# The edge-sum stage: its block, index and edge loads issued from the Scalar queue, with the last loop turn unrolled

A Trainium2 kernel in raw Bass, reviewed for correctness before it was run.

## The reference

~~~python
import numpy as np
import jax
import jax.numpy as jnp
def _softmax(x, axis=-1):
    return jax.nn.softmax(x, axis=axis)
def _gelu(x):
    return jax.nn.gelu(x, approximate=True)
def _silu(x):
    return jax.nn.silu(x)
def _sigmoid(x):
    return jax.nn.sigmoid(x)
def _layernorm(x, axis=-1, eps=1e-05):
    m = jnp.mean(x, axis=axis, keepdims=True)
    v = jnp.var(x, axis=axis, keepdims=True)
    return (x - m) / jnp.sqrt(v + eps)
def _scatter_add(tgt, idx, src, axis=0):
    return tgt.at[idx].add(src)
def _segment_sum(src, seg, n):
    return jax.ops.segment_sum(src, seg, n)
kernel_name = 'mk_gnn_preln_d4_gnn_r8_3beef2'
def setup_inputs(seed: int=0):
    np.random.seed(seed)
    _w = jnp.asarray
    def _rec_inputs():
        import jax
        import jax.numpy as jnp
        _gk = jax.random.key(seed)
        x = -0.0005121 + 1.001 * jax.random.normal(jax.random.fold_in(_gk, 1), (6250, 64), jnp.float32)
        src = jax.random.randint(jax.random.fold_in(_gk, 2), (200000,), 0, 6250, jnp.int32)
        dst = jax.random.randint(jax.random.fold_in(_gk, 3), (200000,), 0, 6250, jnp.int32)
        _o = jnp.argsort(dst, stable=True)
        src = src[_o]
        dst = dst[_o]
        edge_attr_16 = 0.000254156 + 0.999948 * jax.random.normal(jax.random.fold_in(_gk, 11), (200000, 16), jnp.float32)
        edge_attr_64 = -6.74381e-05 + 0.999835 * jax.random.normal(jax.random.fold_in(_gk, 12), (200000, 64), jnp.float32)
        return (x, src, dst, edge_attr_16, edge_attr_64)
    x, src, dst, edge_attr_16, edge_attr_64 = _rec_inputs()
    def _L0_gnn_setup():
        import jax, jax.numpy as jnp
        import numpy as np
        N, E = (6250, 100000)
        NODE_DIM, EDGE_DIM, HEADS = (64, 16, 4)
        C = NODE_DIM // HEADS
        NEG_SLOPE = 0.2
        BN_EPS = 1e-05
        key = jax.random.key(seed)
        ks = jax.random.split(key, 12)
        glorot = lambda k, shape: jax.random.normal(k, shape, jnp.float32) * np.sqrt(2.0 / (shape[0] + shape[-1]))
        return {'x': jax.random.normal(ks[0], (N, NODE_DIM), jnp.float32), 'edge_index': jax.random.randint(ks[1], (2, E), 0, N, jnp.int32), 'edge_attr': jax.random.normal(ks[2], (E, EDGE_DIM), jnp.float32), 'W_l': glorot(ks[3], (NODE_DIM, HEADS * C)), 'b_l': jnp.zeros((HEADS * C,), jnp.float32), 'W_r': glorot(ks[4], (NODE_DIM, HEADS * C)), 'b_r': jnp.zeros((HEADS * C,), jnp.float32), 'W_e': glorot(ks[5], (EDGE_DIM, HEADS * C)), 'att': glorot(ks[6], (HEADS, C)), 'bias': jnp.zeros((HEADS * C,), jnp.float32), 'gamma': jnp.ones((NODE_DIM,), jnp.float32), 'beta': jnp.zeros((NODE_DIM,), jnp.float32)}
    _L0_gnn_all = _L0_gnn_setup()
    _L0_gnn_in = {k: v for k, v in _L0_gnn_all.items() if k in ('W_l', 'b_l', 'W_r', 'b_r', 'W_e', 'att', 'bias', 'gamma', 'beta')}
    del _L0_gnn_all
    def _L1_gnn_setup():
        import jax, jax.numpy as jnp
        import numpy as np
        N_NODES = 12500
        N_EDGES = 200000
        IN_DIM = 64
        OUT_DIM = 64
        T_STEPS = 4
        W_SCALE = 0.01
        key = jax.random.key(seed)
        k0, k1, k2, k3, k4, k5 = jax.random.split(key, 6)
        Xv = jax.random.normal(k0, (N_NODES, IN_DIM), dtype=jnp.float32)
        edge_index = jax.random.randint(k1, (2, N_EDGES), 0, N_NODES, dtype=jnp.int64)
        W1 = jax.random.normal(k2, (OUT_DIM, IN_DIM), dtype=jnp.float32) * W_SCALE
        W2 = jax.random.normal(k3, (OUT_DIM, OUT_DIM), dtype=jnp.float32) * W_SCALE
        W3 = jax.random.normal(k4, (OUT_DIM, OUT_DIM), dtype=jnp.float32) * W_SCALE
        W4 = jax.random.normal(k5, (OUT_DIM, 1), dtype=jnp.float32) * W_SCALE
        return {'Xv': Xv, 'edge_index': edge_index, 'W1': W1, 'W2': W2, 'W3': W3, 'W4': W4}
    _L1_gnn_all = _L1_gnn_setup()
    _L1_gnn_in = {k: v for k, v in _L1_gnn_all.items() if k in ('W1', 'W2', 'W3', 'W4')}
    del _L1_gnn_all
    def _L2_gnn_setup():
        import jax, jax.numpy as jnp
        import numpy as np
        N_NODES = 6250
        N_EDGES = 156250
        D_NODE = 64
        D_EDGE = 64
        M_OUT = 64
        U_OUT = 64
        key = jax.random.key(seed)
        k1, k2, k3, k4, k5, k6 = jax.random.split(key, 6)
        H = jax.random.normal(k1, (N_NODES, D_NODE), dtype=jnp.float32)
        Xe = jax.random.normal(k2, (N_EDGES, D_EDGE), dtype=jnp.float32)
        id_Xe = jax.random.randint(k3, (2, N_EDGES), 0, N_NODES, dtype=jnp.int64)
        M_W = jax.random.normal(k4, (M_OUT, D_NODE + D_EDGE), dtype=jnp.float32) * 0.05
        M_b = jnp.zeros((M_OUT,), dtype=jnp.float32)
        U_W = jax.random.normal(k5, (U_OUT, D_NODE + M_OUT), dtype=jnp.float32) * 0.05
        U_b = jnp.zeros((U_OUT,), dtype=jnp.float32)
        return {'H': H, 'Xe': Xe, 'id_Xe': id_Xe, 'M_W': M_W, 'M_b': M_b, 'U_W': U_W, 'U_b': U_b}
    _L2_gnn_all = _L2_gnn_setup()
    _L2_gnn_in = {k: v for k, v in _L2_gnn_all.items() if k in ('M_W', 'M_b', 'U_W', 'U_b')}
    del _L2_gnn_all
    def _L3_gnn_setup():
        import jax, jax.numpy as jnp
        import numpy as np
        N_NODES = 12500
        N_EDGES = 200000
        D_IN = 64
        D_OUT = 64
        K_HOPS = 2
        key = jax.random.key(seed)
        k1, k2, k3, k4 = jax.random.split(key, 4)
        x = jax.random.normal(k1, (N_NODES, D_IN), dtype=jnp.float32)
        W = jax.random.normal(k2, (D_OUT, D_IN), dtype=jnp.float32) * (1.0 / np.sqrt(D_IN))
        b = jax.random.normal(k3, (D_OUT,), dtype=jnp.float32) * 0.01
        edge_index = jax.random.randint(k4, (2, N_EDGES), 0, N_NODES, dtype=jnp.int64)
        return {'x': x, 'W': W, 'b': b, 'edge_index': edge_index}
    _L3_gnn_all = _L3_gnn_setup()
    _L3_gnn_in = {k: v for k, v in _L3_gnn_all.items() if k in ('W', 'b')}
    del _L3_gnn_all
    return {'x': x, 'src': src, 'dst': dst, 'edge_attr_16': edge_attr_16, 'edge_attr_64': edge_attr_64, 'L0_gnn_W_l': _L0_gnn_in['W_l'], 'L0_gnn_b_l': _L0_gnn_in['b_l'], 'L0_gnn_W_r': _L0_gnn_in['W_r'], 'L0_gnn_b_r': _L0_gnn_in['b_r'], 'L0_gnn_W_e': _L0_gnn_in['W_e'], 'L0_gnn_att': _L0_gnn_in['att'], 'L0_gnn_bias': _L0_gnn_in['bias'], 'L0_gnn_gamma': _L0_gnn_in['gamma'], 'L0_gnn_beta': _L0_gnn_in['beta'], 'L1_gnn_W1': _L1_gnn_in['W1'], 'L1_gnn_W2': _L1_gnn_in['W2'], 'L1_gnn_W3': _L1_gnn_in['W3'], 'L1_gnn_W4': _L1_gnn_in['W4'], 'L2_gnn_M_W': _L2_gnn_in['M_W'], 'L2_gnn_M_b': _L2_gnn_in['M_b'], 'L2_gnn_U_W': _L2_gnn_in['U_W'], 'L2_gnn_U_b': _L2_gnn_in['U_b'], 'L3_gnn_W': _L3_gnn_in['W'], 'L3_gnn_b': _L3_gnn_in['b']}
def reference(x, src, dst, edge_attr_16, edge_attr_64, L0_gnn_W_l, L0_gnn_b_l, L0_gnn_W_r, L0_gnn_b_r, L0_gnn_W_e, L0_gnn_att, L0_gnn_bias, L0_gnn_gamma, L0_gnn_beta, L1_gnn_W1, L1_gnn_W2, L1_gnn_W3, L1_gnn_W4, L2_gnn_M_W, L2_gnn_M_b, L2_gnn_U_W, L2_gnn_U_b, L3_gnn_W, L3_gnn_b):
    import jax
    import jax.numpy as jnp
    def _L0_gnn_ref(x, edge_index, edge_attr, W_l, b_l, W_r, b_r, W_e, att, bias, gamma, beta):
        import jax, jax.numpy as jnp
        import numpy as np
        N, E = (6250, 100000)
        NODE_DIM, EDGE_DIM, HEADS = (64, 16, 4)
        C = NODE_DIM // HEADS
        NEG_SLOPE = 0.2
        BN_EPS = 1e-05
        src, dst = (edge_index[0], edge_index[1])
        n = x.shape[0]
        xl = (x @ W_l + b_l).reshape(n, HEADS, C)
        xr = (x @ W_r + b_r).reshape(n, HEADS, C)
        e = (edge_attr @ W_e).reshape(-1, HEADS, C)
        g = jax.nn.leaky_relu(xl[src] + xr[dst] + e, NEG_SLOPE)
        logits = jnp.einsum('ehc,hc->eh', g, att)
        amax = jax.ops.segment_max(logits, dst, num_segments=n)
        ex = jnp.exp(logits - amax[dst])
        denom = jax.ops.segment_sum(ex, dst, num_segments=n)
        alpha = ex / (denom[dst] + 1e-16)
        msg = xl[src] * alpha[..., None]
        out = jax.ops.segment_sum(msg, dst, num_segments=n).reshape(n, HEADS * C) + bias
        mean = out.mean(axis=0)
        var = out.var(axis=0)
        out = (out - mean) * jax.lax.rsqrt(var + BN_EPS) * gamma + beta
        return jax.nn.gelu(out + x, approximate=False)
    def _L1_gnn_ref(Xv, edge_index, W1, W2, W3, W4):
        import jax, jax.numpy as jnp
        import numpy as np
        N_NODES = 12500
        N_EDGES = 200000
        IN_DIM = 64
        OUT_DIM = 64
        T_STEPS = 4
        W_SCALE = 0.01
        n = Xv.shape[0]
        row = edge_index[0]
        col = edge_index[1]
        deg = jax.ops.segment_sum(jnp.ones(row.shape, Xv.dtype), row, num_segments=n)
        w4 = W4[:, 0]
        v3 = deg[:, None] * jax.nn.relu(w4)[None, :] @ W3.T
        base = Xv @ W1.T + v3
        emb = jnp.zeros((n, W1.shape[0]), Xv.dtype)
        for _ in range(T_STEPS):
            neigh = jax.ops.segment_sum(emb[col], row, num_segments=n)
            emb = jax.nn.relu(base + neigh @ W2.T)
        return emb
    def _L2_gnn_ref(H, Xe, id_Xe, M_W, M_b, U_W, U_b):
        import jax, jax.numpy as jnp
        import numpy as np
        N_NODES = 6250
        N_EDGES = 156250
        D_NODE = 64
        D_EDGE = 64
        M_OUT = 64
        U_OUT = 64
        features = H[id_Xe[0]]
        M_in = jnp.concatenate([features, Xe], axis=1)
        Y = jax.nn.relu(M_in @ M_W.T + M_b)
        Z = jax.ops.segment_sum(Y, id_Xe[1], num_segments=H.shape[0])
        U_in = jnp.concatenate([H, Z], axis=1)
        H_next = jax.nn.relu(U_in @ U_W.T + U_b)
        return H_next
    def _L3_gnn_ref(x, W, b, edge_index):
        import jax, jax.numpy as jnp
        import numpy as np
        N_NODES = 12500
        N_EDGES = 200000
        D_IN = 64
        D_OUT = 64
        K_HOPS = 2
        n = x.shape[0]
        self_loops = jnp.arange(n, dtype=edge_index.dtype)
        row = jnp.concatenate([edge_index[0], self_loops])
        col = jnp.concatenate([edge_index[1], self_loops])
        ones = jnp.ones(row.shape[0], dtype=x.dtype)
        deg = jax.ops.segment_sum(ones, col, num_segments=n)
        deg_inv_sqrt = jnp.where(deg > 0, jax.lax.rsqrt(deg), 0.0).astype(x.dtype)
        norm = deg_inv_sqrt[row] * deg_inv_sqrt[col]
        h = x
        for _ in range(K_HOPS):
            h = jax.ops.segment_sum(norm[:, None] * h[row], col, num_segments=n)
        out = h @ W.T + b
        return jax.nn.relu(out)
    edge_index = jnp.stack([src, dst])
    h = jnp.maximum(_layernorm(x, axis=-1), 0.0)
    x = x + _L0_gnn_ref(h, edge_index, edge_attr_16, L0_gnn_W_l, L0_gnn_b_l, L0_gnn_W_r, L0_gnn_b_r, L0_gnn_W_e, L0_gnn_att, L0_gnn_bias, L0_gnn_gamma, L0_gnn_beta)
    h = jnp.maximum(_layernorm(x, axis=-1), 0.0)
    x = x + _L1_gnn_ref(h, edge_index, L1_gnn_W1, L1_gnn_W2, L1_gnn_W3, L1_gnn_W4)
    h = jnp.maximum(_layernorm(x, axis=-1), 0.0)
    x = x + _L2_gnn_ref(h, edge_attr_64, edge_index, L2_gnn_M_W, L2_gnn_M_b, L2_gnn_U_W, L2_gnn_U_b)
    h = jnp.maximum(_layernorm(x, axis=-1), 0.0)
    x = x + _L3_gnn_ref(h, L3_gnn_W, L3_gnn_b, edge_index)
    return x
_drawn_inputs = setup_inputs
def setup_inputs(seed=0):
    import zlib
    import numpy as np
    out = dict(_drawn_inputs(seed))
    spreads = {'L0_gnn_b_l': (0.0, 0.8),
     'L0_gnn_b_r': (0.0, 0.8),
     'L0_gnn_bias': (0.0, 2.0),
     'L0_gnn_gamma': (1.0, 0.2),
     'L0_gnn_beta': (0.0, 0.1),
     'L2_gnn_M_b': (0.0, 0.1),
     'L2_gnn_U_b': (0.0, 0.287)}
    factors = {'L1_gnn_W4': 3.681, 'L3_gnn_b': 31.124}
    for name, (base, spread) in spreads.items():
        noise = np.random.default_rng([zlib.crc32(name.encode()), seed]).standard_normal(out[name].shape)
        drawn = base * np.exp(spread * noise) if base else spread * noise
        out[name] = jnp.asarray(drawn.astype(out[name].dtype))
    for name, factor in factors.items():
        out[name] = (out[name] * factor).astype(out[name].dtype)
    return out
~~~

## The kernel before

This version passed the check below.

Parts that the change does not touch are left out, as marked.

~~~python
from contextlib import ExitStack
import concourse.bass as bass
from concourse import mybir
F32 = mybir.dt.float32
BF16 = mybir.dt.bfloat16
I32 = mybir.dt.int32
F16 = mybir.dt.float16
ALU = mybir.AluOpType
ACT = mybir.ActivationFunctionType
AX_X = mybir.AxisListType.X
P = 128
D = 64
N = 6250
NT = (N + P - 1) // P
NP = NT * P
E = 200000
HEADS, C = 4, 16
G = 8
NCH = 1568
EP = NCH * P
NG = NCH // G
PAD = NP - 1
WIN = 8
HI = P // WIN
LO = NP // HI
NW = NP // WIN
ITEMS = NCH + NW - 1
IT = (ITEMS + P - 1) // P
CH = 2
CI = 1176
CJ = 6
CB = 7
SLOTS = (6, 6, 6, 4, 6, 6, 4, 4)
CR = 7
NI = CH * CI
BIG = 3.0e38
GB, GQ = 28, 7
NQ = GB // GQ
NBT = NCH // GB
W0 = D + HEADS + 1
APART = 2.0 ** 100
ZW = 1056
ZB = 14
ZR = (EP + NP) * D // (P * ZW * ZB)
BN_EPS = 1e-5
OUTSIDE = 1.0e6
CP, CQ = 112, NCH // 112
ROUND = 1.5 * 2.0 ** 23
PT7 = 7
PIECE = NT // PT7
class Names:
    pass
class InOrder:
    def __init__(self, eng, sem, base=0):
        self.eng, self.sem, self.base, self.n = eng, sem, base, 0
    def __call__(self, ins):
        self.n += 1
        ins.then_inc(self.sem, 1)
        self.eng.wait_ge(self.sem, self.base + self.n)
def repeat(eng, n, turn):
    turn(0)
    with eng.Fori(1, n) as i:
        turn(i)
def wait_reuse(eng, sem, value):
    if not (isinstance(value, int) and value == 0):
        eng.wait_ge(sem, value)
class Stage:
    def __init__(self, nc, name):
# ... lines 69 to 79 left out
    def sb(self, name, shape, dt=F32):
        return self.ctx.enter_context(self.nc.sbuf_tensor(f"{self.name}_{name}", shape, dt))
    def ps(self, name, shape, dt=F32):
        return self.ctx.enter_context(self.nc.psum_tensor(f"{self.name}_{name}", shape, dt))
    def sem(self, name):
        self.sems.append(self.ctx.enter_context(self.nc.semaphore(f"{self.name}_{name}")))
        return self.sems[-1]
    def gather_sem(self, g, name):
        return g.top.ctx.enter_context(self.nc.semaphore(f"{self.name}_{name}"))
# ... lines 89 to 162 left out
def node_table(nc, g, name, src, w, width, bias_row, outs, norm=True, after=None, beside=None):
    with Stage(nc, name) as st:
# ... lines 165 to 181 left out
        PT = 4
        PW = 512 // width
        tg = [range(a, min(a + PT, NT)) for a in range(0, NT, PT)]
        wg = [range(a, min(a + PW, NT)) for a in range(0, NT, PW)]
        with st.block() as block:
# ... lines 187 to 202 left out
            def _(pe):
# ... lines 204 to 209 left out
                K = D if bias_row is None else D + 1
# ... lines 211 to 247 left out
class Degrees:
    J, R, HALF = 28, 2, NCH // 2
    def __init__(self, nc, g, st, part):
        self.nc, self.g, self.part = nc, g, part
        J, R = self.J, self.R
# ... lines 253 to 289 left out
    def sums(self, pe):
        J, R = self.J, self.R
# ... lines 292 to 422 left out
def expand_rows(nc, g, st, res):
    TB = NCH // 14
# ... lines 425 to 431 left out
    with st.block() as block:
# ... lines 433 to 455 left out
        def _(pool):
# ... lines 457 to 460 left out
            pool.wait_ge(s_x, 4)
            pool.wait_ge(s_ix, 1)
            for t in range(NT):
                nc.gpsimd.indirect_dma_start(out=g.xe, in_=res[:, t, D:2 * D], in_offset=None,
# ... lines 465 to 467 left out
            pool.wait_ge(s_sc, 16 * NT)
def turns(eng, n, turn):
    turn(0)
    with eng.Fori(1, n - 1) as i:
        turn(i)
    turn(n - 1)
def edge_loop(nc, g):
    R, GH = 2, GB * HEADS
    at0 = [sum(SLOTS[:t]) for t in range(len(SLOTS) + 1)]
    PLACE = {6: range(6), 4: (0, 1, 3, 4)}
    SL = R * NQ
    TURNS = NBT // R
    LAST = NBT - 1
    with Stage(nc, "att") as st:
# ... lines 482 to 488 left out
        with Stage(nc, "attc") as sc:
# ... lines 490 to 492 left out
            with sc.block() as block:
                @block.sync
                def _(sp):
                    sp.dma_start(dst_i[:, :], g.d["dst_cols"]).then_inc(s_c, 16)
                    sp.dma_start(att[:, :], g.d["L0_att"].partition_broadcast(P)).then_inc(s_c, 16)
                    sp.wait_ge(s_one, 1)
                    for j in range(GQ):
# ... lines 500 to 506 left out
                def _(dve):
# ... lines 508 to 515 left out
                    dve.wait_ge(s_k, 1)
                    nc.vector.tensor_copy(dst[:, :], dst_i[:, :]).then_inc(s_one, 1)
        ix = [st.sb(f"ix{s}", [P, GB], I32) for s in range(R)]
        ends = st.sb("ends", [GH, P + 2], I32)
# ... lines 520 to 522 left out
        S = [st.sb(f"S{s}", [P, GB, P]) for s in range(R)]
# ... lines 524 to 526 left out
        L = [st.sb(f"L{s}", [P, HEADS, GB]) for s in range(R)]
# ... lines 528 to 539 left out
        LT = pt[0:GH, 0:P]
# ... lines 541 to 552 left out
        s_st = [[st.sem(f"st{c}_{b}") for b in range(CR)] for c in range(CH)]
        def known(n, under):
            return isinstance(n, int) and n < under
        with st.block() as block:
# ... lines 557 to 570 left out
            def _(pool):
                def turn(i):
                    for s in range(R):
                        pool.wait_ge(s_ix[s], i * 16 + 16)
                        for k in range(NQ):
                            if not known(i, 1):
                                pool.wait_ge(s_msg, i * SL + (s * NQ + k + 1 - SL))
                            pool.sem_inc(s_go, 1)
                            for j in range(GQ):
                                c = k * GQ + j
                                nc.gpsimd.indirect_dma_start(
                                    out=gl[s][:, c, :], out_offset=None, in_=g.tab_l,
                                    in_offset=bass.IndirectOffsetOnAxis(ap=ix[s][:, c:c + 1], axis=0))\
                                    .then_inc(s_gl[s][k], 16)
                turns(pool, TURNS, turn)
            @block.tensor
            def _(pe):
# ... lines 588 to 599 left out
                def attributes(i, t):
                    k = t % NQ
                    n = i * SL + t
                    if not known(n, 2):
                        pe.wait_ge(s_t1, n - 1)
                    pe.wait_ge(s_ea[k], i * (16 * R) + (16 * (t // NQ) + 16))
                    nc.tensor.matmul(pl[k % 2][:, 0:GQ * D], ea[k][:, :], we[:, :], start=True, stop=False,
                                     skip_group_check=True)
                    pe.wait_ge(s_S, n + 1)
                    pe.wait_ge(s_xe[k], i * (16 * R) + (16 * (t // NQ) + 16))
                def expand(t, j):
# ... lines 611 to 665 left out
            def _(dve):
                v = nc.vector
                def same(i, t):
# ... lines 669 to 673 left out
                    v.tensor_tensor(S[s][:, k * GQ:(k + 1) * GQ, :], dall[k][:, :, :],
                                    spread(dst[:, bass.ds(i * (R * GB) + t * GQ, GQ)].unsqueeze(2), [P, GQ, P]),
                                    ALU.is_equal).then_inc(s_S, 1)
                def items(i, t, c):
                    h, w = t % 2, SLOTS[t]
# ... lines 679 to 681 left out
                    v.tensor_tensor(ohv[c][h][:, 0:w, :, :], spread(c_row2[:, :, :].unsqueeze(1), [P, w, P, 2]),
                                    spread(g.vals[:, bass.ds(n0, w), :].unsqueeze(2), [P, w, P, 2]), ALU.is_equal)\
                        .then_inc(s_oh[c], 1)
                    v.tensor_tensor(ohl[c][h][:, 0:w // 2, :, :], spread(c_lo2[:, :, :].unsqueeze(1), [P, w // 2, LO, 2]),
                                    spread(g.lo[:, bass.ds(n0, w)].rearrange("p (j two) -> p j two", two=2).unsqueeze(2),
                                           [P, w // 2, LO, 2]), ALU.is_equal).then_inc(s_oh[c], 1)
                def logits(i, n, b, s, k):
                    step = InOrder(dve, s_step, n * 3 + (b * 4 + 4))
                    dve.wait_ge(s_pl, n + 1)
                    dve.wait_ge(s_gl[s][k], i * (16 * GQ) + 16 * GQ)
                    v.tensor_tensor(t1[:, :, :], pl[k % 2][:, 0:GQ * D].rearrange("p (c d) -> p c d", d=D),
                                    gl[s][:, k * GQ:(k + 1) * GQ, :], ALU.add).then_inc(s_t1, 1)
# ... lines 694 to 723 left out
                def turn(i):
                    for t in range(SL):
# ... lines 726 to 728 left out
                        for c in range(CH):
                            items(i, t, c)
                        if k == 1 and known(b, 1):
                            v.memset(apart[:, :], 0.0).then_inc(s_step, 4)
                        elif k == 1:
                            softmax(b - 1, i * SL + (t - 1))
                        if k == 2 and not known(b, 1):
                            messages(b - 1, 1 - s)
                        if t:
                            logits(i, i * SL + (t - 1), b if k else b - 1, s if k else 1 - s, (k - 1) % NQ)
                        elif not known(i, 1):
                            logits(i - 1, i * SL + (-1), b - 1, 1, NQ - 1)
                turns(dve, TURNS, turn)
                logits(TURNS - 1, NBT * NQ - 1, LAST, LAST % R, NQ - 1)
                softmax(LAST, NBT * NQ)
                messages(LAST, LAST % R)
            @block.scalar
            def _(act):
                def load_group(n, k, s, i):
                    c0 = n * GQ
                    if not known(n, NQ):
                        act.wait_ge(s_pl, n + (1 - NQ))
                    act.dma_start(ea[k][:, :], g.d["ea16"][bass.ds(c0 * 16, GQ * 16), :]).then_inc(s_ea[k], 16)
                    act.dma_start(xe[k][:, :, :], g.xe[0:EP, :].rearrange("(p c) d -> p c d", p=P)
                                  [:, bass.ds(c0, GQ), :]).then_inc(s_xe[k], 16)
                def load_dst(n, k):
                    c0 = n * GQ
                    if not known(n, NQ):
                        act.wait_ge(s_S, n + (1 - NQ))
                    act.dma_start(dall[k][:, :, :].rearrange("p g e -> p (g e)"),
                                  g.d["dst"][bass.ds(c0 * P, GQ * P)].partition_broadcast(P)).then_inc(s_dall[k], 16)
                def load_index(b, s, done):
                    for k in range(NQ):
                        wait_reuse(act, s_gl[s][k], done)
                    act.dma_start(ix[s][:, :], g.d["src_cols"][:, bass.ds(b * GB, GB)]).then_inc(s_ix[s], 16)
                def load_ends(b):
                    wait_reuse(act, s_sub, b)
                    for h in range(HEADS):
                        act.dma_start(ends[h * GB:(h + 1) * GB, :], g.d["dst_edges"][bass.ds(b * GB, GB), :])\
                            .then_inc(s_ends, 16)
                def weights(b):
# ... lines 770 to 783 left out
                def keep_sums(b, s, q):
# ... lines 785 to 787 left out
                    if q == NQ - 1:
                        act.wait_ge(s_ev, b * NQ + NQ)
                        act.wait_ge(s_top, b + 1)
                        act.dma_start(g.tot0[:, bass.ds(b * GB, GB), :], o[s][:, :, :]).then_inc(s_out[s], 16)
                def count(i, t, c, m):
                    n, times = at0[t] + m, CB * CJ // CR
# ... lines 794 to 796 left out
                def turn(i):
                    if known(i, 1):
                        load_index(0, 0, 0)
                        load_index(1, 1, 0)
                        load_ends(0)
                        for n in range(3):
                            load_dst(n, n)
                            load_group(n, n, 0, 0)
                    final = isinstance(i, int) and i == TURNS - 1
                    for t in range(SL):
                        s, k = divmod(t, NQ)
                        b = i * R + s
                        first, second = not known(b, 1), not known(b, 2)
                        if not (final and t + 3 >= SL):
                            load_dst(i * SL + (t + 3), (k + 3) % NQ)
                        place = PLACE[SLOTS[t]]
                        for m in range(CJ):
                            if m in place:
                                for c in range(CH):
                                    count(i, t, c, place.index(m))
                            if m == 1 and not (final and t + 3 >= SL):
                                load_group(i * SL + (t + 3), (k + 3) % NQ, s, i)
                            if k == 1 and first and m == 4:
                                weights(b - 1)
                            if k == 1 and first and m == 5:
                                by_edge(b - 1, 1 - s, i + (s - 1))
                            if k == 2 and first and m == 3:
                                load_ends(b)
                            if k == 1 and m == 4 and first and not (final and s == 1):
                                load_index(b + 1, 1 - s, i * (16 * GQ) + (0 if s == 0 else 16 * GQ))
                            if k == 3 and first and m in (2, 5):
                                keep_sums(b - 1, 1 - s, m // 3)
                            if k < 2 and second and m == 3:
                                keep_sums(b - 2, s, 2 + k)
                turns(act, TURNS, turn)
                keep_sums(LAST - 1, 0, 2)
                keep_sums(LAST - 1, 0, 3)
# ... lines 834 to 838 left out
                    act.wait_ge(s_out[s], 16 * TURNS)
        old = st.sb("old", [P, LO], BF16)
        s_old, s_sm, s_join = (st.sem(k) for k in ("old", "sm", "join"))
        with st.block() as block:
            @block.sync
            def _(sp):
                row = sp.value_load(g.joinw[0:1, 0:1], min_val=0, max_val=(NW - 1) * P)
                sp.dma_start(old[:, :], g.A[bass.ds(row, P), :]).then_inc(s_old, 16)
                sp.wait_ge(s_sm, 1)
                sp.dma_start(g.A[bass.ds(row, P), :], old[:, :]).then_inc(s_join, 16)
                sp.wait_ge(s_join, 16)
            @block.vector
            def _(dve):
                dve.wait_ge(s_old, 16)
                nc.vector.scalar_tensor_tensor(out=old[:, :], in0=acc[0][CR - 1][:, :], scalar=g.joink[:, 0:1],
                                               in1=old[:, :], op0=ALU.mult, op1=ALU.add).then_inc(s_sm, 1)
def sum_chunks(nc, g, name, wb):
    with Stage(nc, name) as st:
        R, RB = 2, 4
        KB, TB = 4, 4
        blocks = [range(q, min(q + KB, NT)) for q in range(0, NT, KB)]
        NK = len(blocks)
        halves = (range(0, (NK + 1) // 2), range((NK + 1) // 2, NK))
        dst_i = st.sb("dst_i", [P, NCH], I32)
        dst = st.sb("dst", [P, NCH])
        wbs = st.sb("wbs", [D, D])
        eye = st.sb("eye", [P, P], BF16)
        ixs = [st.sb(f"ixs{s}", [P, G], I32) for s in range(RB)]
        dall = [st.sb(f"dall{s}", [P, G, P], I32) for s in range(RB)]
        ea = [st.sb(f"ea{s}", [D, G * P]) for s in range(RB)]
        S = [st.sb(f"S{s}", [P, G, P]) for s in range(RB)]
        gl = [st.sb(f"gl{s}", [P, G, D]) for s in range(RB)]
        t1 = [st.sb(f"t1{s}", [P, G, D]) for s in range(RB)]
        msg = [st.sb(f"msg{s}", [P, G, D]) for s in range(RB)]
        o = [st.sb(f"o{s}", [P, G, D]) for s in range(RB)]
        a = [st.sb(f"a{s}", [P, NP], BF16) for s in range(R)]
        at = [st.sb(f"at{s}", [P, NT, P], BF16) for s in range(R)]
        pb = [st.ps(f"pb{s}", [P, G, D]) for s in range(R)]
        pm = [st.ps(f"pm{s}", [P, G, D]) for s in range(R)]
        pt = [st.ps(f"pt{k}", [P, 512]) for k in range(TB)]
        s_c, s_k, s_one, s_go, s_tp, s_tv = (st.sem(k) for k in ("c", "k", "one", "go", "tp", "tv"))
        s_msg, s_mm, s_ev, s_a, s_st, s_mb, s_t1 = (
            [st.sem(f"{k}{s}") for s in range(R)] for k in ("msg", "mm", "ev", "a", "st", "mb", "t1"))
        s_da, s_S, s_out, s_ea, s_ix = ([st.sem(f"{k}{s}") for s in range(RB)] for k in ("da", "S", "out", "ea", "ix"))
        s_gl = [st.gather_sem(g, f"gl{s}") for s in range(RB)]
        def wait_earlier(eng, sem, u):
            if not (isinstance(u, int) and u < 2):
                eng.wait_ge(sem, u - 1)
        Arows = g.A[0:NP * HI, :].rearrange("(n h) l -> n (h l)", h=HI)
        with st.block() as block:
            @block.sync
            def _(sp):
                sp.dma_start(dst_i[:, :], g.d["dst_cols"]).then_inc(s_c, 16)
                sp.dma_start(wbs[:, :], wb).then_inc(s_c, 16)
                sp.wait_ge(s_c, 32)
                sp.sem_inc(s_k, 1)
            @block.vector
            def _(dve):
                nc.vector.tensor_copy(eye[:, :], g.ident[:, :]).then_inc(s_one, 1)
                dve.wait_ge(s_k, 1)
                nc.vector.tensor_copy(dst[:, :], dst_i[:, :]).then_inc(s_one, 1)
        def steps(eng, body):
            for h in range(2):
                body(h, 0, R - 1, 0, h)
            def turn(i):
                for s in range(R):
                    for h in range(2):
                        body(i * (2 * R) + (2 * s + 2 + h), i * R + (s + 1), s, i if s < R - 1 else i + 1, h)
            repeat(eng, NT // R, turn)
        with st.block() as block:
            @block.sync
            def _(sp):
                def body(u, dt, b, n, h):
                    if h == 0:
                        if not (isinstance(dt, int) and dt < 2):
                            sp.wait_ge(s_tp, dt * NK + (-NK))
                        sp.dma_start(a[b][:, :], Arows[bass.ds(dt * P, P), :]).then_inc(s_a[b], 16)
                    for s in range(R):
                        c0 = u * (R * G) + s * G
                        q = h * R + s
                        wait_reuse(sp, s_gl[q], dt * (16 * G))
                        sp.dma_start(ixs[q][:, :], g.d["src_cols"][:, bass.ds(c0, G)]).then_inc(s_ix[q], 16)
                        wait_reuse(sp, s_S[q], dt)
                        sp.dma_start(dall[q][:, :, :].rearrange("p g e -> p (g e)"),
                                     g.d["dst"][bass.ds(c0 * P, G * P)].partition_broadcast(P)).then_inc(s_da[q], 16)
                        wait_earlier(sp, s_mb[s], u)
                        sp.dma_start(ea[q][:, :], g.d["ea64T"][:, bass.ds(c0 * P, G * P)]).then_inc(s_ea[q], 16)
                steps(sp, body)
            @block.vector
            def _(dve):
                def body(u, dt, b, n, h):
                    for s in range(R):
                        c0 = u * (R * G) + s * G
                        q = h * R + s
                        wait_earlier(dve, s_mm[s], u)
                        dve.wait_ge(s_da[q], dt * 16 + 16)
                        nc.vector.tensor_tensor(
                            S[q][:, :, :], dall[q][:, :, :],
                            spread(dst[:, bass.ds(c0, G)].unsqueeze(2), [P, G, P]), ALU.is_equal)\
                            .then_inc(s_S[q], 1)
                        dve.wait_ge(s_mb[s], u + 1)
                        dve.wait_ge(s_gl[q], dt * (16 * G) + 16 * G)
                        nc.vector.tensor_tensor(t1[q][:, :, :], pb[s][:, :, :], gl[q][:, :, :], ALU.add)\
                            .then_inc(s_t1[s], 1)
                steps(dve, body)
            @block.tensor
            def _(pe):
                def body(u, dt, b, n, h):
                    for s in range(R):
                        wait_reuse(pe, s_t1[s], u)
                        pe.wait_ge(s_ea[h * R + s], dt * 16 + 16)
                        for j in range(G):
                            mm = nc.tensor.matmul(pb[s][:, j, :], ea[h * R + s][:, j * P:(j + 1) * P], wbs[:, :],
                                                  start=True, stop=True)
                        mm.then_inc(s_mb[s], 1)
                    if h == 0:
                        pe.wait_ge(s_a[b], n * 16 + 16)
                    for k in halves[h]:
                        before = k - TB if k >= TB else max(j for j in range(NK) if j % TB == k % TB) - NK
                        if before >= 0 or not (isinstance(dt, int) and dt == 0):
                            pe.wait_ge(s_tv, dt * NK + (before + 1))
                        for m, q in enumerate(blocks[k]):
                            mm = nc.tensor.matmul(pt[k % TB][:, m * P:(m + 1) * P], a[b][:, q * P:(q + 1) * P],
                                                  eye[:, :], start=True, stop=True)
                        mm.then_inc(s_tp, 1)
                    for s in range(R):
                        wait_reuse(pe, s_ev[s], u)
                        pe.wait_ge(s_S[h * R + s], dt + 1)
                        pe.wait_ge(s_msg[s], u + 1)
                        for j in range(G):
                            mm = nc.tensor.matmul(pm[s][:, j, :], S[h * R + s][:, j, :], msg[h * R + s][:, j, :],
                                                  start=True, stop=True)
                        mm.then_inc(s_mm[s], 1)
                steps(pe, body)
            @block.scalar
            def _(act):
                def body(u, dt, b, n, h):
                    if h == 0:
                        wait_reuse(act, s_st[b], n * 16)
                    for k in halves[h]:
                        r = blocks[k]
                        act.wait_ge(s_tp, dt * NK + (k + 1))
                        nc.scalar.activation(at[b][:, r[0]:r[-1] + 1, :],
                                             pt[k % TB][:, 0:len(r) * P].rearrange("p (m e) -> p m e", e=P), ACT.Copy)\
                            .then_inc(s_tv, 1)
                    if h == 1:
                        act.wait_ge(s_tv, dt * NK + NK)
                        act.dma_start(g.AT[bass.ds(dt * P, P), :], at[b][:, :, :].rearrange("p t e -> p (t e)"))\
                            .then_inc(s_st[b], 16)
                    for s in range(R):
                        wait_earlier(act, s_mm[s], u)
                        act.wait_ge(s_t1[s], u + 1)
                        nc.scalar.activation(msg[h * R + s][:, :, :], t1[h * R + s][:, :, :], ACT.Relu)\
                            .then_inc(s_msg[s], 1)
                    for s in range(R):
                        c0 = u * (R * G) + s * G
                        q = h * R + s
                        wait_reuse(act, s_out[q], dt * 16)
                        act.wait_ge(s_mm[s], u + 1)
                        nc.scalar.activation(o[q][:, :, :], pm[s][:, :, :], ACT.Copy).then_inc(s_ev[s], 1)
                        act.wait_ge(s_ev[s], u + 1)
                        act.dma_start(tot_rows(g, c0), o[q][:, :, :]).then_inc(s_out[q], 16)
                steps(act, body)
                for q in range(RB):
                    act.wait_ge(s_out[q], 16 * (NG // RB))
                act.wait_ge(s_st[0], 16 * (NT // R))
                act.wait_ge(s_st[1], 16 * (NT // R + 1))
            @block.gpsimd
            def _(pool):
                def body(u, dt, b, n, h):
                    for s in range(R):
                        q = h * R + s
                        wait_earlier(pool, s_t1[s], u)
                        pool.wait_ge(s_ix[q], dt * 16 + 16)
                        pool.sem_inc(s_go, 1)
                        for j in range(G):
                            nc.gpsimd.indirect_dma_start(
                                out=gl[q][:, j, :], out_offset=None, in_=g.tab_l,
                                in_offset=bass.IndirectOffsetOnAxis(ap=ixs[q][:, j:j + 1], axis=0))\
                                .then_inc(s_gl[q], 16)
                steps(pool, body)
def tot_rows(g, c0):
    return g.tot64[:, bass.ds(c0, G), :]
def combine_chunks(nc, g, name, W, U):
    tot = g.tot64.rearrange("p c w -> (p c) w")
    carries = g.car64
    FIRST = 36
    B = 14
    BP = NCH // B
    with Stage(nc, name) as st:
        lrow = st.sb("lrow", [BP, B, W])
        LT = st.sb("LT", [W, NCH])
        m = st.sb("m", [W, NCH])
        mi = st.sb("mi", [W, NCH], I32)
        mp = st.sb("mp", [W, NCH], I32)
        CT = st.sb("CT", [W, NCH])
        crow = st.sb("crow", [BP, B, W])
        V = st.sb("V", [P, NT, W])
        pt = [st.ps(f"pt{k}", [P, 512]) for k in range(2)]
        s_l, s_t, s_tc, s_d, s_o = (st.sem(k) for k in ("l", "t", "tc", "d", "o"))
        s_g, s_sc = st.gather_sem(g, "rows"), st.gather_sem(g, "carries")
        s_m = st.sem("m")
        with st.block() as block:
            @block.sync
            def _(sp):
                sp.dma_start(lrow[:, :, :], g.tot64[P - 1].rearrange("(b p) w -> p b w", p=BP)).then_inc(s_l, 16)
                sp.dma_start(mi[:, :], g.d["last"].partition_broadcast(W)).then_inc(s_m, 16)
                sp.dma_start(mp[:, :], g.d["last_prev"].partition_broadcast(W)).then_inc(s_m, 16)
                sp.wait_ge(s_l, 16)
                sp.wait_ge(s_m, 32)
# ... lines 1049 to 1098 left out
def combine_softmax(nc, g, name, U):
    tot = g.tot0.rearrange("p c w -> (p c) w")
    carries = g.car0
    FIRST = 36
    B = 14
    BP = NCH // B
    W, WM = W0, W0 + HEADS
    with Stage(nc, name) as st:
        lrow = st.sb("lrow", [BP, B, WM])
        lmax = st.sb("lmax", [BP, B, W])
        LT = st.sb("LT", [W, NCH])
        LM = st.sb("LM", [W, NCH])
# ... lines 1111 to 1113 left out
        CM = st.sb("CM", [W, NCH])
        f1 = st.sb("f1", [W, NCH])
        CT = st.sb("CT", [W, NCH])
        crow = st.sb("crow", [BP, B, WM])
        V = st.sb("V", [P, NT, WM])
# ... lines 1119 to 1121 left out
        pt = [st.ps(f"pt{k}", [P, 512]) for k in range(2)]
        s_l, s_t, s_tc, s_d, s_o, s_z, s_a = (st.sem(k) for k in ("l", "t", "tc", "d", "o", "z", "a"))
        s_g, s_sc = st.gather_sem(g, "rows"), st.gather_sem(g, "carries")
        s_m = st.sem("m")
        with st.block() as block:
            @block.sync
            def _(sp):
                sp.dma_start(lrow[:, :, :], g.tot0[P - 1].rearrange("(b p) w -> p b w", p=BP)).then_inc(s_l, 16)
                sp.dma_start(mi[:, :], g.d["last"].partition_broadcast(W)).then_inc(s_m, 16)
                sp.dma_start(mp[:, :], g.d["last_prev"].partition_broadcast(W)).then_inc(s_m, 16)
                sp.wait_ge(s_l, 16)
                sp.wait_ge(s_m, 32)
# ... lines 1134 to 1153 left out
            def _(dve):
# ... lines 1155 to 1173 left out
                step(v.scalar_tensor_tensor(out=f1[:, 1:NCH], in0=f1[:, 1:NCH], scalar=0.0, in1=m[:, 1:NCH],
                                            op0=ALU.min, op1=ALU.add))
                dve.wait_ge(s_a, 1)
                step(v.tensor_tensor(LT[:, :], LT[:, :], LM[:, :], ALU.mult))
                dve.wait_ge(s_a, 2)
                step(v.tensor_tensor_scan(CT[:, :], f1[:, :], LT[:, :], 0.0, ALU.mult, ALU.add))
                for b in range(2 * B):
# ... lines 1181 to 1185 left out
            def _(act):
                act.wait_ge(s_d, 8)
                nc.scalar.activation(LM[:, :], LM[:, :], ACT.Exp).then_inc(s_a, 1)
                act.wait_ge(s_d, 10)
                nc.scalar.activation(f1[:, :], f1[:, :], ACT.Exp).then_inc(s_a, 1)
            @block.gpsimd
            def _(pool):
# ... lines 1193 to 1206 left out
        with st.block() as block:
            @block.vector
            def _(dve):
# ... lines 1210 to 1217 left out
                for k in range(2):
                    step(v.tensor_tensor(e[:, k, :, :], e[:, k, :, :], top_[:, :, :], ALU.subtract))
                dve.wait_ge(s_a, 3)
                for k, (flag, T) in enumerate(((g.has, V), (g.con, U))):
                    step(v.tensor_tensor(T[:, :, 0:W], T[:, :, 0:W], spread(flag[:, :].unsqueeze(2), full), ALU.mult))
# ... lines 1223 to 1228 left out
            def _(act):
                act.wait_ge(s_z, 9)
                nc.scalar.activation(e[:, :, :, :].rearrange("p k t h -> p (k t h)"),
                                     e[:, :, :, :].rearrange("p k t h -> p (k t h)"), ACT.Exp).then_inc(s_a, 1)
def attention_update(nc, g, U):
    with Stage(nc, "bn") as st:
# ... lines 1235 to 1245 left out
        with st.block() as block:
            @block.sync
            def _(sp):
                for t, a in zip(row, (g.d["L0_bias"], g.d["L0_gamma"], g.d["L0_beta"])):
                    sp.dma_start(t[:, :], a.partition_broadcast(P)).then_inc(s_c, 16)
                sp.wait_ge(s_c, 48)
            @block.vector
            def _(dve):
# ... lines 1254 to 1274 left out
                step(v.tensor_scalar(var[:, :], ps[:, D:2 * D], 1.0 / N, BN_EPS, ALU.mult, ALU.add))
                dve.wait_ge(s_a, 1)
                step(v.reciprocal(var[:, :], var[:, :]))
                step(v.tensor_tensor(var[:, :], var[:, :], row[1][:, :], ALU.mult))
                step(v.tensor_tensor(o[:, :, :], o[:, :, :], node(var[:, :]), ALU.mult))
                step(v.tensor_tensor(o[:, :, :], o[:, :, :], node(row[2][:, :]), ALU.add))
                step(v.tensor_tensor(o[:, :, :], o[:, :, :], g.h[:, :, :], ALU.add))
                dve.wait_ge(s_a, 2)
                step(v.tensor_tensor(g.x[:, :, :], g.x[:, :, :], sq[:, :, :], ALU.add))
            @block.tensor
# ... lines 1285 to 1290 left out
            def _(act):
                act.wait_ge(s_d, 12)
                nc.scalar.activation(var[:, :], var[:, :], ACT.Sqrt).then_inc(s_a, 1)
                act.wait_ge(s_d, 17)
                nc.scalar.activation(sq[:, :, :], o[:, :, :], ACT.Gelu).then_inc(s_a, 1)
class ItemRows:
    def __init__(self, nc, g, st):
# ... lines 1298 to 1313 left out
    def windows(self, sp):
# ... lines 1315 to 1319 left out
        sp.wait_ge(self.s_w, 48)
        sp.dma_start(self.cur[:, :], g.scr_win[1:IT * P + 1].partition_broadcast(P)).then_inc(self.s_b, 16)
        sp.dma_start(self.near[:, :], g.scr_win[0:IT * P].partition_broadcast(P)).then_inc(self.s_b, 16)
def item_columns(nc, g, rows):
    dr, sr, cur, near, win, s_b = rows.dr, rows.sr, rows.cur, rows.near, g.win, rows.s_b
    with Stage(nc, "itemc") as st:
# ... lines 1326 to 1330 left out
        with st.block() as block:
            @block.sync
            def _(sp):
                sp.wait_ge(s_e, 1)
                sp.dma_start(near[:, :], g.scr_win[2:IT * P + 2].partition_broadcast(P)).then_inc(s_b, 16)
                sp.wait_ge(s_b, 48)
            @block.vector
# ... lines 1338 to 1390 left out
def layer1(nc, g):
    PASSES, GR = 3, NT // PIECE
    CW = PIECE * P
    with Stage(nc, "l1") as st:
# ... lines 1395 to 1444 left out
        STEP = 6
        MORE = STEP * GR
        def known(n, under):
            return isinstance(n, int) and n < under
        def groups(eng, p, body):
            body(p * GR, p % 2, True)
            def turn(i):
# ... lines 1452 to 1454 left out
        with st.block() as block:
# ... lines 1456 to 1470 left out
            def _(pe):
# ... lines 1472 to 1485 left out
                for p in range(PASSES):
                    def body(n, k, first):
                        if not known(n, 2):
                            pe.wait_ge(s_add, n - 1)
# ... lines 1490 to 1508 left out
            def _(dve):
# ... lines 1510 to 1514 left out
                for p in range(PASSES):
                    def body(n, k, first):
                        i = n - p * GR
                        dve.wait_ge(s_used[GR - 1], n + 1)
# ... lines 1519 to 1539 left out
def node_product(nc, g, name, srcs, w, out, post=None):
    K = D * len(srcs)
# ... lines 1542 to 1590 left out
def add_relu(nc, g, name, t, bias):
    with Stage(nc, name) as st:
        row = st.sb("row", [P, D])
        s_c, s_d = st.sem("c"), st.sem("d")
        with st.block() as block:
            @block.sync
            def _(sp):
                sp.dma_start(row[:, :], bias.partition_broadcast(P)).then_inc(s_c, 16)
                sp.wait_ge(s_c, 16)
            @block.vector
# ... lines 1601 to 1607 left out
def layer2(nc, g):
    node_table(nc, g, "tab2", g.h, g.d["L2_MhT"], D, g.d["L2_Mb"], [g.tab_l])
    sum_chunks(nc, g, "sum2", g.d["L2_MxT"])
    with Stage(nc, "l2") as st:
        Z = st.sb("Z", [P, NT, D])
# ... lines 1613 to 1625 left out
def hops(nc, g, y):
    R, TURNS = PIECE, NT // PIECE
    HOPS = 2
    with Stage(nc, "l3") as st:
# ... lines 1630 to 1646 left out
        FIRST, STEP = 2, 6
        NEXT = FIRST + STEP * TURNS
        per = (STEP + 2, 2)
        def ready(hop, c):
            return FIRST + STEP * (c + 1) if hop == 0 else NEXT + per[0] * (c + 1)
        def tiles(eng, body):
            def turn(i):
                for s in range(R):
                    body(i, s, i * R + s)
            repeat(eng, TURNS, turn)
        with st.block() as block:
            @block.scalar
            def _(act):
                act.wait_ge(s_d, 1)
                nc.scalar.activation(dis[:, :, :], dis[:, :, :], ACT.Sqrt).then_inc(s_a, 1)
            @block.sync
            def _(sp):
# ... lines 1664 to 1676 left out
            def _(pe):
                for hop in range(HOPS):
                    done = hop * TURNS
                    def body(i, s, dt):
                        wait_reuse(pe, s_y[s], i + done)
                        pe.wait_ge(s_in[s], (i + done) * 16 + 16)
# ... lines 1683 to 1690 left out
            def _(dve):
                v = nc.vector
                step = InOrder(dve, s_d)
                step(v.tensor_scalar(dis[:, :, 0], g.deg_dst[:, :], 1.0, None, ALU.add))
                dve.wait_ge(s_a, 1)
                step(v.reciprocal(dis[:, :, :], dis[:, :, :]))
                for i in range(TURNS):
# ... lines 1698 to 1716 left out
def scratch(nc, g):
    def dram(name, shape, dt=F32):
        return nc.dram_tensor(name, shape, dt).ap()
# ... lines 1720 to 1833 left out
def kernel(**inputs):
# ... lines 1835 to 1838 left out
    for name, a in lay_out(inputs).items():
        arrays[f"in_{name}"] = a
        d[name] = nc.dram_tensor(f"in_{name}", a.shape, mybir.dt.from_np(a.dtype), kind="ExternalInput").ap()
    out = nc.dram_tensor("out_x", (N, D), F32, kind="ExternalOutput").ap()
# ... lines 1843 to 1846 left out
~~~

## The change

The stage that sums relu messages per chunk and transposes the count matrix had its input loads on a separate Sync program. The change puts them on the Scalar engine, two half-steps ahead. A matrix block is loaded as soon as the previous user of its buffer has been transposed, and a group's index, destination and edge tiles as soon as the Relu two half-steps earlier is issued. The first loads move into a prologue. The shared loop driver becomes `turns`, whose last turn is plain Python, so the prefetch can stop at the end of the data.

~~~diff
--- before.py
+++ after.py
@@ -880,8 +880,10 @@
         s_msg, s_mm, s_ev, s_a, s_st, s_mb, s_t1 = (
             [st.sem(f"{k}{s}") for s in range(R)] for k in ("msg", "mm", "ev", "a", "st", "mb", "t1"))
         s_da, s_S, s_out, s_ea, s_ix = ([st.sem(f"{k}{s}") for s in range(RB)] for k in ("da", "S", "out", "ea", "ix"))
         s_gl = [st.gather_sem(g, f"gl{s}") for s in range(RB)]
+        def known(n, under):
+            return isinstance(n, int) and n < under
         def wait_earlier(eng, sem, u):
             if not (isinstance(u, int) and u < 2):
                 eng.wait_ge(sem, u - 1)
         Arows = g.A[0:NP * HI, :].rearrange("(n h) l -> n (h l)", h=HI)
@@ -903,28 +905,10 @@
             def turn(i):
                 for s in range(R):
                     for h in range(2):
                         body(i * (2 * R) + (2 * s + 2 + h), i * R + (s + 1), s, i if s < R - 1 else i + 1, h)
-            repeat(eng, NT // R, turn)
+            turns(eng, NT // R, turn)
         with st.block() as block:
-            @block.sync
-            def _(sp):
-                def body(u, dt, b, n, h):
-                    if h == 0:
-                        if not (isinstance(dt, int) and dt < 2):
-                            sp.wait_ge(s_tp, dt * NK + (-NK))
-                        sp.dma_start(a[b][:, :], Arows[bass.ds(dt * P, P), :]).then_inc(s_a[b], 16)
-                    for s in range(R):
-                        c0 = u * (R * G) + s * G
-                        q = h * R + s
-                        wait_reuse(sp, s_gl[q], dt * (16 * G))
-                        sp.dma_start(ixs[q][:, :], g.d["src_cols"][:, bass.ds(c0, G)]).then_inc(s_ix[q], 16)
-                        wait_reuse(sp, s_S[q], dt)
-                        sp.dma_start(dall[q][:, :, :].rearrange("p g e -> p (g e)"),
-                                     g.d["dst"][bass.ds(c0 * P, G * P)].partition_broadcast(P)).then_inc(s_da[q], 16)
-                        wait_earlier(sp, s_mb[s], u)
-                        sp.dma_start(ea[q][:, :], g.d["ea64T"][:, bass.ds(c0 * P, G * P)]).then_inc(s_ea[q], 16)
-                steps(sp, body)
             @block.vector
             def _(dve):
                 def body(u, dt, b, n, h):
                     for s in range(R):
@@ -971,8 +955,22 @@
                         mm.then_inc(s_mm[s], 1)
                 steps(pe, body)
             @block.scalar
             def _(act):
+                def load_block(dt, b):
+                    if not known(dt, 2):
+                        act.wait_ge(s_tp, dt * NK + (-NK))
+                    act.dma_start(a[b][:, :], Arows[bass.ds(dt * P, P), :]).then_inc(s_a[b], 16)
+                def load_group(u, dt, h, s):
+                    c0 = u * (R * G) + s * G
+                    q = h * R + s
+                    wait_reuse(act, s_gl[q], dt * (16 * G))
+                    act.dma_start(ixs[q][:, :], g.d["src_cols"][:, bass.ds(c0, G)]).then_inc(s_ix[q], 16)
+                    wait_reuse(act, s_S[q], dt)
+                    act.dma_start(dall[q][:, :, :].rearrange("p g e -> p (g e)"),
+                                  g.d["dst"][bass.ds(c0 * P, G * P)].partition_broadcast(P)).then_inc(s_da[q], 16)
+                    wait_earlier(act, s_mb[s], u)
+                    act.dma_start(ea[q][:, :], g.d["ea64T"][:, bass.ds(c0 * P, G * P)]).then_inc(s_ea[q], 16)
                 def body(u, dt, b, n, h):
                     if h == 0:
                         wait_reuse(act, s_st[b], n * 16)
                     for k in halves[h]:
@@ -984,21 +982,30 @@
                     if h == 1:
                         act.wait_ge(s_tv, dt * NK + NK)
                         act.dma_start(g.AT[bass.ds(dt * P, P), :], at[b][:, :, :].rearrange("p t e -> p (t e)"))\
                             .then_inc(s_st[b], 16)
+                        if not (isinstance(dt, int) and dt + 2 >= NT):
+                            load_block(dt + 2, b)
                     for s in range(R):
                         wait_earlier(act, s_mm[s], u)
                         act.wait_ge(s_t1[s], u + 1)
                         nc.scalar.activation(msg[h * R + s][:, :, :], t1[h * R + s][:, :, :], ACT.Relu)\
                             .then_inc(s_msg[s], 1)
+                        if not (isinstance(dt, int) and dt + 1 >= NT):
+                            load_group(u + 2, dt + 1, h, s)
                     for s in range(R):
                         c0 = u * (R * G) + s * G
                         q = h * R + s
                         wait_reuse(act, s_out[q], dt * 16)
                         act.wait_ge(s_mm[s], u + 1)
                         nc.scalar.activation(o[q][:, :, :], pm[s][:, :, :], ACT.Copy).then_inc(s_ev[s], 1)
                         act.wait_ge(s_ev[s], u + 1)
                         act.dma_start(tot_rows(g, c0), o[q][:, :, :]).then_inc(s_out[q], 16)
+                load_block(0, R - 1)
+                for h in range(2):
+                    for s in range(R):
+                        load_group(h, 0, h, s)
+                load_block(1, 0)
                 steps(act, body)
                 for q in range(RB):
                     act.wait_ge(s_out[q], 16 * (NG // RB))
                 act.wait_ge(s_st[0], 16 * (NT // R))
~~~

## The check

The check is the build for the chip, then a run in the instruction-level simulator with its race detector on. The run must end, and the outputs must be finite and agree with the reference within bounds. The ways it can end:

A. it passes
B. a data race: two accesses to the same memory (SBUF, PSUM or DRAM) that nothing orders, a PSUM bank conflict among them
C. a semaphore race: a wait that different increments can meet, or an increment or clear that is not ordered with a wait and can change what the wait sees
D. deadlock or hang: instructions wait on each other for ever, whether the build finds the cycle, the simulator stops, or the run times out
E. NaN or inf turns up in an output or on the way
F. wrong values: finite, but they differ from the reference by more than the check allows
G. a read of memory that was never written or still holds another tile's data, or an access out of bounds
H. the build refuses the kernel: no space, an operand or instruction that the hardware rules do not allow, or a check of the builder such as low-precision accumulation
I. the chip stops the program with an error

## The review, before the run

Numbers: NT = 49, NK = 13, R = 2, G = 8, and u = 2·dt + h runs 0..97. `turns(eng, NT // R, turn)` gives turn 0, a loop over i = 1..22, and turn 23 in Python. With dt = 0 ahead of the turns, every engine still covers dt = 0..48.

**Deadlock.** This is the main risk, because Scalar now both feeds and drains the pipeline.
- In body u, `load_group(u + 2, dt + 1, h, s)` waits for `s_gl[q]` ≥ (dt+1)·128, `s_S[q]` ≥ dt+1 and `s_mb[s]` ≥ u+1.
- Scalar has just passed `act.wait_ge(s_t1[s], u + 1)`. Vector raises that only after its own S op and its waits on `s_mb[s]` ≥ u+1 and `s_gl[q]` ≥ dt·128+128, so all three waits are already met.
- `load_block(dt + 2, b)` waits for `s_tp` ≥ (dt+1)·13. The h = 1 copies have just waited up to that value.
- In the other direction, Scalar's waits in body u need Tensor u, Vector u and Pool u. Their inputs were issued in body u−2 or the prologue; a block comes from h = 1 of dt−2.
- Tensor's third section needs `s_msg[s]` ≥ u+1. Both Relus precede the first `s_mm[s]` ≥ u+1 wait. No cycle.

**Start.** The prologue loads block 0 into a[1], groups u = 0 and 1 into q = 0..3, and block 1 into a[0]. The guards skip these waits: value 0 in `wait_reuse`, u < 2 in `wait_earlier`, `known(dt, 2)`. The first reuse, `load_group(2, 1, 0, s)`, waits for s_gl ≥ 128, s_S ≥ 1 and s_mb ≥ 1. `load_block(2, 1)` waits for s_tp ≥ 13.

**End and bounds.** The largest dt inside the loop is 46, giving block 48 and group dt 47, both legal. In turn 23, dt = 47 skips the block and loads groups u = 96 and 97, with largest c0 = 97·16+8 = 1560. dt = 48 skips both. A `Fori` reaching i = 23 would overrun, but `edge_loop` uses the same driver and look-ahead and passed.

**Buffer parity.** dt = 0 uses b = 1, odd dt uses b = 0 and even dt uses b = 1, so dt+2 shares b. s_a[1] gets 25 loads and s_a[0] gets 24, matching `n * 16 + 16`.

**Reuse in flight.**
- a[b]: the old reader is Tensor's transpose, ordered by s_tp.
- ixs: the old reader is the gathers, ordered by the full count in s_gl.
- dall: the old reader is Vector's compare, ordered by s_S.
- ea: the old reader is the pb matmuls, ordered by s_mb.
- Orders for gl, t1, msg, o, at and PSUM are untouched. These are the orders the Sync program had.

**Semaphores.** Each load semaphore belongs to one buffer, and its next increment is issued only after the consumer's wait on the previous one. For the moved loads, two DMAs never share a count in flight. The Trainium skill's DMA page ("DMA: Bandwidth & Descriptors") warns that sharing one between DMAs in flight lets a wait pass early; that does not occur here.

**Issue order on Scalar.** A DMA may start before the preceding ACTIVATE finishes, but the loads touch nothing that Scalar computes on. The two stores keep their waits on s_tv and s_ev.

**Build.** Names resolve: `turns` is at module level, `known` is local. Both HWDGE queues are allowed, and `edge_loop` already loads from Scalar with dynamic offsets. More dynamic values live on one engine, a small register risk. A block without a Sync program should be harmless, since other blocks omit engines. SBUF and PSUM allocation is unchanged.

**Numerics.** The arithmetic is the same, in the same order.

Least trust: the load calls inside Scalar's `body`, where one wait ahead of its producer would stall everything. By the counts above, none is.

Chances: A 93%, B 1.5%, C 1%, D 2%, E 0.3%, F 0.7%, G 0.5%, H 0.8%, I 0.2%.
Forecast: A.

## The result

The version passed the check. It also gave the right result on a Trainium2 chip.

## Which parts matter

Each of these was run through the same check:

- the change without its part at lines 907 to 926 (from `repeat(eng, NT // R, turn)`) of the kernel before: was refused by the build ("IndexError: For AP AP { tensor: Py(0x7fb3fb74db20), offset: Int(0), ap: BoxedI64Pairs([[6272, 6272], [1, 6272]]), const_val: None, runtime_checks: RuntimeChecks(None), dep_tracking_offset: None }, index DynSlice(start=RuntimeValue(val=BinaryOp(left=RuntimeValue(val=BinaryOp(left=RuntimeValue(val=BinaryOp(left=RuntimeValue(val=RegisterHandles(handles=(RegisterHandle(name="Activation_Activation_repeat_fori_18346_i_snap_18349", engine=Activation),)), min_val=1, max_val=23, guaranteed_mod_val=0, out_of_modulus=1), right=RuntimeValue(val=2, min_val=2, max_val")

## Why

The version passed the check, and it gave the right result on a Trainium2 chip. The change moves the loads to Scalar but keeps each buffer's old reuse condition. It then shortens the loop by one turn so that the look-ahead stays inside the data.

**End of the data (a run touches this).** NT = 49, so `turns(eng, NT // R, turn)` runs turn 0, a loop over i = 1..22, and turn 23 in Python. Inside the loop dt is at most 46. `load_block(dt + 2, b)` then reaches block 48, rows 6144 to 6271 of 6272. In the last turn dt is an int, so `if not (isinstance(dt, int) and dt + 2 >= NT):` skips blocks 49 and 50, and the matching group guard stops after u = 97.

The run without lines 907 to 926 keeps `repeat`, whose loop reaches i = 23. There dt is an expression, the guard cannot fire, and block 49 would start at row 6272. The build refused with an IndexError. It names a 6272 by 6272 access pattern, which fits `Arows`, and an Activation register with `min_val=1, max_val=23`.

**Matrix blocks.** `act.wait_ge(s_tp, dt * NK + (-NK))`, called with dt + 2, means (dt + 1)·13. The h = 1 copies have just waited up to that count, so Tensor has finished with a[b], and the wait costs nothing. The parity holds because dt and dt + 2 share b. s_a[1] receives 25 loads and s_a[0] receives 24, which matches `n * 16 + 16`.

A slip would be to load the block at h = 0. In Scalar's h = 0 body that wait would stand before the Relus. In Tensor's order, `pe.wait_ge(s_msg[s], u + 1)` stands before the second half of the transposes. Scalar would wait for those transposes, and Tensor would wait for the Relus: a deadlock (not run).

**Groups.** `load_group(u + 2, dt + 1, h, s)` waits for s_gl[q] ≥ (dt + 1)·128, s_S[q] ≥ dt + 1 and s_mb[s] ≥ u + 1. These are the removed Sync program's formulas. They order the new loads after the gathers, the compare and the pb matmuls that read the old tiles. Scalar has already passed `act.wait_ge(s_t1[s], u + 1)`. Vector issues that add after its compare and after its own waits on s_mb and s_gl, so the conditions do not depend on a later Scalar instruction.

**Start.** The prologue loads block 0 into a[1], groups u = 0 and 1 into q = 0..3, and block 1 into a[0]. Leaving out `load_block(1, 0)` would let Tensor wait for ever on s_a[0] at dt = 1 (not run).

**Not settled.** The run with a part left out also kept the Sync program, so every load would have been issued twice. The build stopped first, so the effect of that is unknown. That run shows the loop bound is needed, but it does not test the waits one by one. Nothing shown says whether the change is faster.

## On a chip

For this version the chip run answered the main question: the result was right there too. The simulator pass alone would have left open the real order in which DMAs finish; the Trainium skill's page "DMA: Bandwidth & Descriptors" says that an issuing engine's DMAs need not complete in order and that only the full count of 16 proves arrival. For the moved loads the code waits for full counts on a semaphore that belongs to one buffer, but the number of chip runs and their timing are not shown.

## The review in hindsight

The forecast was right. The step that decided it was tracing Scalar's waits inside `body`. The review showed that everything `load_group` and `load_block` wait for is already met or is produced without a later Scalar instruction, and it checked the opposite direction through Tensor's `s_msg[s]` wait.

It also saw the bound correctly: "A `Fori` reaching i = 23 would overrun". The run that kept `repeat` was refused with an index built from a loop register whose maximum is 23.

One phrase is loose: "`edge_loop` uses the same driver and look-ahead and passed". The driver is the same, but `edge_loop` looks three groups ahead with its own `final` guard, while this stage looks two half-steps and two blocks ahead. The review's own count, with 46 as the largest dt in the loop, takes the end of the `Fori` as excluded. The comparison supports that, since one more turn in the loop would overrun `edge_loop`'s data too, and the `max_val=23` in the refused run, where the loop was `Fori(1, 24)`, agrees.

## What to carry to other kernels

When loads are moved ahead of their use inside a hardware loop, compute the largest index that the look-ahead reaches at the loop's last value. A guard written with `isinstance(dt, int)` cannot act on a loop register, so a kernel that relies on such a guard must unroll the turns that need it; here the build refused the form that left the last turn in the loop. When loads move onto an engine that also drains the pipeline, place each load's wait against that engine's other instructions and check that none of the producers needs one that comes later.
